# A change to a kernel

A Trainium2 kernel in raw Bass. Each change is traced through the code before it is run; then its result is given, and at the end why.

## The inputs

From the reference program:

~~~python
kernel_name = 'mk_adaln_ffn_d1_seqx_r8_3cc887'
~~~

The reference program's inputs, by name, type and shape:

~~~text
x: float32 [4, 256, 128]
cond_64: float32 [4, 64]
mask_BxS_bf1: bool [4, 256]
L0_cond_g_norm: float32 [128]
L0_cond_Wq: float32 [128, 1024]
L0_cond_Wkv: float32 [128, 128]
L0_cond_q_scale: float32 [64]
L0_cond_k_scale: float32 [64]
L0_cond_null_attn_bias: float32 [16]
L0_cond_w0: float32 [1, 128]
L0_cond_b0: float32 [128]
L0_cond_g0: float32 [128]
L0_cond_w1: float32 [128, 128]
L0_cond_b1: float32 [128]
L0_cond_g1: float32 [128]
L0_cond_w2: float32 [128, 16]
L0_cond_b2: float32 [16]
L0_cond_Wout: float32 [1024, 128]
L0_cond_g_out: float32 [128]
L0_ffn_n1_w: float32 [128]
L0_ffn_n2_w: float32 [128]
L0_ffn_wq: float32 [128, 128]
L0_ffn_wk: float32 [128, 128]
L0_ffn_wv: float32 [128, 128]
L0_ffn_wo: float32 [128, 128]
L0_ffn_qn_w: float32 [8]
L0_ffn_kn_w: float32 [8]
L0_ffn_gate_w: float32 [4, 128]
L0_ffn_e0_up: float32 [256, 128]
L0_ffn_e0_down: float32 [128, 256]
L0_ffn_e1_w1: float32 [256, 128]
L0_ffn_e1_w2: float32 [256, 128]
L0_ffn_e1_down: float32 [128, 256]
L0_ffn_e2_l1: float32 [256, 128]
L0_ffn_e2_l2: float32 [256, 256]
L0_ffn_e2_l3: float32 [256, 256]
L0_ffn_e2_l4: float32 [128, 256]
L0_ffn_e3_down: float32 [128, 128]
L0_ffn_e3_up: float32 [256, 128]
L0_ffn_e3_out: float32 [128, 256]
~~~

## The kernel

This version passes the check below. Parts that the changes do not touch are left out, as marked.

~~~python
from contextlib import ExitStack
import concourse.bass as bass
from concourse import mybir
F32 = mybir.dt.float32
BF16 = mybir.dt.bfloat16
U8 = mybir.dt.uint8
ALU = mybir.AluOpType
ACT = mybir.ActivationFunctionType
AX = mybir.AxisListType
P = 128
B, S, D = 4, 256, 128
T = S // P
H, DH = 16, 64
M = H // 2
HD = D // H
HID = 256
E = 4
SLOT = (0, 1, 0, 0, 1, 0)
PART_STEPS = 8
GROUPS = ((0, 2 * T, 0), (2 * T, T, 3072), (3 * T, T, 3072))
OFF = 32
DN = D - OFF
KEYS = S + 1
GT = 3 * P
EPS = 1.1920929e-07
FAR = 1e30
ROOM = 60.0
C_GN, C_N1, C_N2, C_QS, C_KS, C_NK, C_QN, C_KN = range(8)
R_GO, R_W0, R_B0, R_G0, R_B1, R_G1 = (D * i for i in range(6))
R_QS, R_KS, R_NV = (6 * D + DH * i for i in range(3))
R_QN, R_KN = 6 * D + 3 * DH, 6 * D + 3 * DH + HD
R_ALL = R_KN + HD
A_KK, A_V, A_W1, A_W2 = 0, P, P + DH, 2 * P + DH
A_Q = A_W2 + H
A_O = A_Q + H * DH
A_ALL = A_O + M * D
W_QKV = 0
W_O = W_QKV + 3 * D
W_G = W_O + DN
# ... lines 40 to 47 left out
W_DN = W_U3 + HID
W_ALL = W_DN + E * 2 * DN
def adaln_ffn(nc, x_d, cols_d, rows_d, small_d, mask_d, wa_d, wb_d, out_d):
    with ExitStack() as ctx:
        def sb(name, shape, dt=F32):
            return ctx.enter_context(nc.sbuf_tensor(name, shape, dt))
        def ps(name, shape):
            return ctx.enter_context(nc.psum_tensor(name, shape, F32))
        def sem(name):
            return ctx.enter_context(nc.semaphore(name))
        table_d = nc.dram_tensor("bias_table", (H, GT), F32, kind="Internal").ap()
        qinv_d = nc.dram_tensor("q_inverse_norms", (B, P, S), F32, kind="Internal").ap()
        null_d = nc.dram_tensor("null_weights", (H, S), F32, kind="Internal").ap()
        zinv_d = nc.dram_tensor("softmax_inverse_sums", (B, P, S), F32, kind="Internal").ap()
# ... lines 62 to 174 left out
        banks = ps("banks", [P, 4096])
# ... lines 176 to 181 left out
        names = """ld_x ld_cols ld_rows ld_small ld_mask ld_wa ld_wb
# ... lines 183 to 188 left out
            kf_ready vf_ready ocm_ready qk_chunk qk_x exp_done px_exp px_ready mult_done pv_done z_done o_evac
            zmax_done zinv_ready zinv_stored zinv_spread on_ready y_done y_parts y_stat y_var y_rstd y_norm x2_done
            r_stat r_var r_rstd h2_ready h2_turned hT2_ready qkv_done raw_ready sq2_ready s64_ready r64_ready qkn_ready
            v2_done sq_x_ready p3_dve
            v2f_ready operands_zeroed part_done parts_ready parts_turned operands2_ready qk2_chunk exp2_done pv2_done o2_evac o2_turned ao_ready ao_turned
            aoT_ready wo_done x3_done p4_dve
# ... lines 195 to 198 left out
        def spread_from(dram, b, g, e):
            src = dram[b]
            return bass.AP(tensor=src.tensor, offset=src.offset + (2 * g + e) * S, ap=[[0, DH], [32 * S, 4], [1, S]])
        def nulls_in(e):
            return bass.AP(tensor=null_d.tensor, offset=e * S, ap=[[2 * S, 1], [2 * S, M], [1, S]])
        def tiles(a, b):
            return a[:, bass.ds(T * b, T)]
        def quarter(a, h):
            return a[:, 4 * h:4 * (h + 1)]
        def raw_of(a, i):
            n = GROUPS[i][1]
            return a[:, n * (i // 2):n * (i // 2 + 1)]
        def halves(a, n):
            return a.rearrange("p (a c) -> p a c", a=n)
        @block.sync
        def _(sp):
# ... lines 215 to 221 left out
            def spread_queries(b):
                sp.wait_ge(s["qinv_ready"], b + 1)
                sp.dma_start(qinv_d[b], qin[:, b]).then_inc(s["qinv_stored"], 16)
                sp.wait_ge(s["qinv_stored"], 16 * (b + 1))
                if not isinstance(b, int):
                    sp.wait_ge(s["q_done"], b)
                for g in range(2):
                    for e in range(2):
                        sp.dma_start(spread[DH * e:DH * (e + 1), 4 * g:4 * g + 4], spread_from(qinv_d, b, g, e)).then_inc(s["qinv_spread"], 16)
# ... lines 231 to 264 left out
        def _(pool):
            n = [0]
            def step(ins):
                n[0] += 1
                ins.then_inc(s["zeroed"], 1)
                pool.wait_ge(s["zeroed"], n[0])
            pool.iota(pos[:], pattern=[[P, T]], base=0, channel_multiplier=1,
                      allow_small_or_imprecise_dtypes=True).then_inc(s["pos_ready"], 1)
            for buf, value in ((minus_half, -0.5), (ln_eps, 1e-5), (ident, 0.0), (later, 0.0), (last_row, 0.0), (sum_rows, 0.0),
                               (tri, 1.0), (half_ones, 0.5), (rms_eps, EPS * D)):
                pool.memset(buf[:], value)
            step(pool.memset(xk[:, :, P - 1:P], 0.0))
            pool.affine_select(out=ident[:], in_=ident[:], compare_op=ALU.not_equal, fill=1.0, base=0,
                               pattern=[[-1, P]], channel_multiplier=1)
            pool.affine_select(out=later[:], in_=later[:], compare_op=ALU.is_ge, fill=-FAR, base=0,
                               pattern=[[1, P]], channel_multiplier=-1)
            pool.memset(last_row[:, P - 1:P], 1.0)
            for k in range(4):
                pool.memset(sum_rows[:, k, k:k + 1], 1.0)
            pool.affine_select(out=tri[:], in_=tri[:], compare_op=ALU.is_ge, fill=0.0, base=-1,
                               pattern=[[1, E], [-1, E]], channel_multiplier=0).then_inc(s["consts"], 1)
            def rstd(var, eps, ve_, out, ready, done, count, base):
                pool.wait_ge(ready, base + 1)
                pool.tensor_tensor(ve_, var, eps[:, 0:var.shape[1]], ALU.add).then_inc(count, 1)
                pool.wait_ge(count, base + 1)
                pool.tensor_tensor(out, ve_, minus_half[:, 0:var.shape[1]], ALU.pow).then_inc(done, 1)
            pool.wait_ge(s["consts"], 1)
            rstd(mv_x[:, :, 1], ln_eps, ve_x[:], rs_x[:], s["x_stat"], s["x_rstd"], s["x_var"], 0)
            rstd(bmv[:, :, 1], ln_eps, bve[:], brs[:], s["bias_var"], s["bias_rstd"], s["bias_pool"], 0)
            for buf in (vn, px, table, ebx, zeros, keo, v2f):
                pool.memset(buf[:], 0.0)
            pool.tensor_copy(ident_bf[:], ident[:])
            pool.tensor_copy(later_bf[:], later[:]).then_inc(s["cleared"], 1)
            rstd(bmv[:, :, 1], ln_eps, bve[:], brs[:], s["bias_var"], s["bias_rstd"], s["bias_pool"], 1)
            def queries(b):
                pool.wait_ge(s["qinv_spread"], 64 * (b + 1))
                pool.tensor_tensor(qt[:, b], qt[:, b], spread[:], ALU.mult).then_inc(s["q_done"], 1)
            def operands(b):
                pool.wait_ge(s["keo_done"], 2 * (b + 1))
                pool.wait_ge(s["vn_done"], T)
                pool.wait_ge(s["mask_ready"], 1)
                pool.wait_ge(s["qk_chunk"], 6 * b)
                pool.wait_ge(s["qk_x"], b)
                pool.tensor_copy(kf[:], keo[:, b]).then_inc(s["kf_ready"], 1)
                pool.wait_ge(s["z_done"], 2 * b)
                pool.tensor_copy(vf[:], vn[:, b])
                pool.tensor_tensor(ocm[:], sum_rows[:, None, :, :].to_broadcast([P, 3, 4, 32]),
                                   mask[:, b, :, None, None].to_broadcast([P, 3, 4, 32]), ALU.mult).then_inc(s["vf_ready"], 1)
            def normalised(b):
                pool.wait_ge(s["zinv_spread"], 64 * (b + 1))
                pool.wait_ge(s["o_evac"], 2 * (b + 1))
                pool.wait_ge(s["y_done"], b)
                pool.tensor_tensor(on[:], o_raw[:], spread[:], ALU.mult).then_inc(s["on_ready"], 1)
                rstd(mv[:, :, 1], ln_eps, ve[:], rs[:], s["y_stat"], s["y_rstd"], s["y_var"], b)
            pool.memset(parts[:], 0.0)
            queries(0)
            operands(0)
            with pool.Fori(1, B - 1) as b:
                queries(b)
            operands(1)
            queries(B - 1)
            normalised(0)
            operands(2)
            normalised(1)
            def group_rstd(i):
                n = GROUPS[i][1]
                rstd(sum_sq[:, 0:n], rms_eps, ve_rms[:, 0:n], rs_rms[:, 0:n], s["r_stat"], s["r_rstd"], s["r_var"], i)
            def values2_in_place(b):
                pool.wait_ge(s["pv2_done"], 2 * b)
                pool.tensor_copy(v2f[:, :, :, 0:HD], v2[:, b]).then_inc(s["v2f_ready"], 1)
            operands(B - 1)
            group_rstd(0)
            pool.wait_ge(s["qk_chunk"], 6 * (B - 1))
            pool.memset(qt[:, 1], 0.0).then_inc(s["operands_zeroed"], 1)
            normalised(B - 2)
            group_rstd(1)
            pool.wait_ge(s["v2_done"], 1)
            values2_in_place(0)
            normalised(B - 1)
            group_rstd(2)
            pool.wait_ge(s["v2_done"], 3)
            with pool.Fori(1, B) as b:
                values2_in_place(b)
            for h in range(2):
                rstd(sum_sq[:], rms_eps, ve_rms[:], rs_rms[:], s["f_stat"], s["f_rstd"], s["f_var"], h)
                pool.wait_ge(s["x3_done"], 2 * (h + 1))
                pool.tensor_tensor(quarter(x, h), quarter(x, h), quarter(x2, h), ALU.add).then_inc(s["xs_ready"], 1)
        @block.scalar
        def _(act):
            nc_ = nc.scalar
            def bias_tanh(layer):
                act.wait_ge(s["bias_tanh_in"], layer + 1)
                nc_.activation(ht, hb, ACT.Tanh, scale=0.5).then_inc(s["bias_tanh"], 1)
            def bias_table():
                act.wait_ge(s["bias_top"], 1)
                nc_.activation(table[:, P - 1:P - 1 + S], mb[0:H, S:2 * S], ACT.Exp, bias=top[:, 3:4]).then_inc(s["table_ready"], 1)
                nc_.activation(null_row[:], zeros[0:H, :], ACT.Exp, bias=top[:, 0:1]).then_inc(s["null_ready"], 1)
            def norms(b):
                def queries(g):
                    act.wait_ge(s["q_proj"], 2 * b + g + 1)
                    nc_.activation(qsq[:, 4 * g:4 * g + 4], halves(sc[:, 1024 * g:1024 * (g + 1)], 4), ACT.Square).then_inc(s["qsq_ready"], 1)
                    nc_.copy(qt[:, b, 4 * g:4 * g + 4], halves(sc[:, 1024 * g:1024 * (g + 1)], 4)).then_inc(s["q_raw"], 1)
                queries(0)
                act.wait_ge(s["k_proj"], b + 1)
                nc_.activation(ksq[:, 0:P - 1], oa[:, 0:P - 1], ACT.Square)
                nc_.activation(ksq[:, P:KEYS], oa[:, P:KEYS], ACT.Square).then_inc(s["ksq_ready"], 1)
                act.wait_ge(s["keo_done"], 2 * b)
                nc_.copy(kr[:, 0:P - 1], oa[:, 0:P - 1])
                nc_.copy(kr[:, P:KEYS], oa[:, P:KEYS]).then_inc(s["kr_ready"], 1)
                queries(1)
                if isinstance(b, int):
                    bias_table()
                    nc_.preload_act_table(ACT.Sqrt)
                act.wait_ge(s["kmax_ready"], b + 1)
                nc_.activation(ksr[:], kmx[:], ACT.Sqrt).then_inc(s["ksqrt_ready"], 1)
                act.wait_ge(s["qmax_ready"], b + 1)
                nc_.activation(qsr[:], qmx[:], ACT.Sqrt).then_inc(s["qsqrt_ready"], 1)
            bias_tanh(0)
            act.wait_ge(s["ld_cols"], 16)
            nc_.copy(kr[:, P - 1:P], cols[:, C_NK:C_NK + 1])
            nc_.activation(ksq[:, P - 1:P], cols[:, C_NK:C_NK + 1], ACT.Square)
            bias_tanh(1)
            norms(0)
            nc_.preload_act_table(ACT.Sqrt)
            with act.Fori(1, B) as b:
                norms(b)
            act.wait_ge(s["shifts"], 1)
            nc_.preload_act_table(ACT.Exp)
            def group_read(i):
                first, n, at = GROUPS[i]
                act.wait_ge(s["qkv_done"], i + 1)
                group = halves(banks[:, at:at + 512 * n], n)
                nc_.copy(raw_of(qk_raw, i), group[:, :, 0:2 * D]).then_inc(s["raw_ready"], 1)
                nc_.copy(v2[:, first // T:(first + n) // T].rearrange("p b t h d -> p (b t) (h d)"), group[:, :, 2 * D:3 * D]).then_inc(s["v2_done"], 1)
                act.wait_ge(s["raw_ready"], i + 1)
                nc_.activation(raw_of(sq2, i), raw_of(qk_raw, i), ACT.Square).then_inc(s["sq2_ready"], 1)
            def group_roots(i):
                n = GROUPS[i][1]
                act.wait_ge(s["s64_ready"], i + 1)
                nc_.activation(r64[:, 0:n], v64[:, 0:n], ACT.Sqrt).then_inc(s["r64_ready"], 1)
                nc_.preload_act_table(ACT.Exp)
            def exps(b, last=False):
                def chunk(c):
                    act.wait_ge(s["qk_chunk"], 6 * b + c + 1)
                    if not (isinstance(b, int) and b == 0):
                        act.wait_ge(s["z_done"], 2 * b - 1 + c // 3)
                    nc_.activation(pb[c], sc[:, 1024 * (c % 2):1024 * (c % 2 + 1)], ACT.Exp,
                                   bias=shift1[:, 3:4]).then_inc(s["exp_done"], 1)
                def evacuate(g):
                    act.wait_ge(s["pv_done"], 2 * b + g + 1)
                    act.wait_ge(s["on_ready"], b)
                    nc_.copy(o_raw[:, 4 * g:4 * g + 4], halves(oa, 4)).then_inc(s["o_evac"], 1)
                chunk(0)
                chunk(1)
                act.wait_ge(s["qk_x"], b + 1)
                nc_.activation(px[0:2], mb[0:2, 0:32].rearrange("p (e m q) -> p e m q", e=2, m=M), ACT.Exp,
                               bias=shift1[0:2, 3:4]).then_inc(s["px_exp"], 1)
                chunk(2)
                chunk(3)
                chunk(4)
                evacuate(0)
                chunk(5)
                if last:
                    group_read(0)
                    group_roots(0)
                evacuate(1)
            exps(0)
            with act.Fori(1, B - 1) as b:
                exps(b)
            exps(B - 1, True)
            def chunk2(b, c):
                act.wait_ge(s["qk2_chunk"], 6 * b + c + 1)
                if not (isinstance(b, int) and b == 0):
                    act.wait_ge(s["pv2_done"], 2 * b - 1 + c // 3)
                nc_.activation(pb[c], sc[:, 1024 * SLOT[c]:1024 * (SLOT[c] + 1)], ACT.Exp, bias=shift2[:, 3:4]).then_inc(s["exp2_done"], 1)
            def evacuate2(b, g):
                act.wait_ge(s["pv2_done"], 2 * b + g + 1)
                act.wait_ge(s["o2_turned"], b)
                nc_.copy(o2s[:, g], oa[:, 512 * g:512 * (g + 1)]).then_inc(s["o2_evac"], 1)
            def turned(b):
                act.wait_ge(s["ao_turned"], b + 1)
                nc_.copy(aoT[:], tm[:, 0:S]).then_inc(s["aoT_ready"], 1)
            def second_group(b, group=None):
                chunk2(b, 3)
                if group:
                    group_read(group)
                chunk2(b, 4)
                evacuate2(b, 0)
                chunk2(b, 5)
                evacuate2(b, 1)
                if group:
                    group_roots(group)
            for c in range(3):
                chunk2(0, c)
            second_group(0, 1)
            group_read(2)
            group_roots(2)
            with act.Fori(1, B) as b:
                for c in range(3):
                    chunk2(b, c)
                turned(b - 1)
                second_group(b)
            def unit(b, n, out, func=ACT.Gelu, scale=1.0, width=512):
                act.wait_ge(s["u_done"], 8 * b + n + 1)
                src = sc[:, 512 * (n % 4):512 * (n % 4) + width]
                nc_.activation(out, src if width < 512 else halves(src, 2), func, scale=scale).then_inc(s["u_act"], 1)
            def first_units(b):
                unit(b, 0, h2a)
                unit(b, 1, h3a, width=S)
                act.wait_ge(s["down_done"], 2 * b)
                unit(b, 2, h0)
                unit(b, 3, h2b)
            def last_units(b):
                unit(b, 4, th1, ACT.Tanh, 0.5)
                unit(b, 6, h3b)
                unit(b, 7, h2c)
            nc_.preload_act_table(ACT.Gelu)
            first_units(0)
            turned(B - 1)
            last_units(0)
            act.wait_ge(s["gates"], 7)
            nc_.activation(ga[2][:], lg[:], ACT.Exp).then_inc(s["gate_exp"], 1)
            nc_.preload_act_table(ACT.Gelu)
            with act.Fori(1, B) as b:
                first_units(b)
                last_units(b)
        @block.vector
        def _(dve):
            v = nc.vector
            n = [0]
            def step(ins):
                n[0] += 1
                ins.then_inc(s["bias_dve"], 1)
                dve.wait_ge(s["bias_dve"], n[0])
            def row(r, width=D):
                return rows[:, r:r + width]
            step(v.memset(pair_rows[:], 0.0))
# ... lines 502 to 504 left out
            def bias_stats():
                for t in range(T):
                    last = v.bn_stats(bst[:, t], hb[:, t])
                step(last)
                for t in range(T):
                    last = v.bn_aggr(bmv[:, t], bst[:, t])
                last.then_inc(s["bias_var"], 1)
            def bias_norm(layer, gain):
                dve.wait_ge(s["bias_rstd"], layer + 1)
                for t in range(T):
                    last = v.tensor_scalar(hb[:, t], hb[:, t], bmv[:, t, 0:1], brs[:, t:t + 1], ALU.subtract, ALU.mult)
                step(last)
                v.tensor_tensor(hb, hb, row(gain)[:, None, :].to_broadcast([P, T, D]), ALU.mult).then_inc(s["bias_tanh_in"], 1)
            def bias_silu(layer):
                dve.wait_ge(s["bias_tanh"], layer + 1)
                v.scalar_tensor_tensor(hb, ht, 1.0, hb, ALU.add, ALU.mult).then_inc(s["bias_turn_in"], 1)
            def bias_transposed(layer):
                dve.wait_ge(s["bias_turned"], layer + 1)
                v.tensor_scalar(hT[:], mb[:, 0:S], 0.5, None, ALU.mult).then_inc(s["bias_hT"], 1)
            def transposed(h):
                dve.wait_ge(s["xt_done"], h + 1)
                gain = cols[:, C_GN:C_GN + 1]
                src = halves(sc[:, 512 * h:512 * (h + 1)], T)
                dst = xk[:, T * h:T * (h + 1)]
                v.tensor_scalar(xb[:, T * h:T * (h + 1)], src, gain, None, ALU.mult)
                v.tensor_scalar(dst[:, :, 0:P - 1], src[:, :, P - 2::-1], gain, None, ALU.mult)
                v.tensor_scalar(dst[:, :, P:S], src[:, :, S - 2:P - 2:-1], gain, None, ALU.mult)
                v.tensor_scalar(dst[:, :, S:KEYS], src[:, :, S - 1:S], gain, None, ALU.mult).then_inc(s["xb_ready"], 1)
            def values(h):
                dve.wait_ge(s["v_proj"], h + 1)
                for i in range(T):
                    b, at = T * h + i, 512 * h + 3 * DH * i
                    v.tensor_tensor(vn[:, b, 0:2], halves(oa[:, at:at + 2 * DH], 2), mask[:, b, 0:2, None].to_broadcast([P, 2, DH]), ALU.mult)
                    last = v.tensor_tensor(vn[0:2, b, 2:3], oa[0:2, None, at + 2 * DH:at + 3 * DH], mask[0:2, b, 2:3, None].to_broadcast([2, 1, DH]),
                                           ALU.mult)
                last.then_inc(s["vn_done"], 1)
# ... lines 541 to 611 left out
            def square_sums(first, n, stat):
                part = x2[:, first:first + n]
                v.tensor_tensor(sq_x[:, 0:n], part, part, ALU.mult).then_inc(s["sq_x_ready"], 1)
                n_sq[0] += 1
                dve.wait_ge(s["sq_x_ready"], n_sq[0])
                v.tensor_reduce(sum_sq[:, 0:n, None], sq_x[:, 0:n], AX.X, ALU.add).then_inc(stat, 1)
            def over_rms(first, n, ready):
                v.tensor_tensor(xc[:, first:first + n], x2[:, first:first + n], rs_rms[:, 0:n, None].to_broadcast([P, n, D]),
                                ALU.mult).then_inc(ready, 1)
            def group_sums(i):
                first, n, _ = GROUPS[i]
                dve.wait_ge(s["x2_done"], (first + n) // T)
                square_sums(first, n, s["r_stat"])
            def group_scaled(i):
                first, n, _ = GROUPS[i]
                dve.wait_ge(s["r_rstd"], i + 1)
                over_rms(first, n, s["h2_ready"])
            def group_gain(i):
                n = GROUPS[i][1]
                dve.wait_ge(s["h2_turned"], i + 1)
                v.tensor_scalar(hT2[:, 0:D * n], (zb if i else mb)[:, 0:D * n], cols[:, C_N1:C_N1 + 1], D ** 0.5, ALU.mult, ALU.mult).then_inc(s["hT2_ready"], 1)
            def group_head_sums(i):
                n = GROUPS[i][1]
                dve.wait_ge(s["sq2_ready"], i + 1)
                v.tensor_reduce(s64[:, 0:n], raw_of(sq2, i).rearrange("p t (h d) -> p t h d", d=HD), AX.X, ALU.add).then_inc(s["p3_dve"], 1)
                dve.wait_ge(s["p3_dve"], 2 * i + 1)
                v.tensor_scalar(v64[:, 0:n], s64[:, 0:n], 1.0 / HD, EPS, ALU.mult, ALU.add).then_inc(s["s64_ready"], 1)
            def group_normalised(i):
                first, n, _ = GROUPS[i]
                dve.wait_ge(s["r64_ready"], i + 1)
                v.reciprocal(i64[:, 0:n], r64[:, 0:n]).then_inc(s["p3_dve"], 1)
                dve.wait_ge(s["p3_dve"], 2 * i + 2)
                for w in range(2):
                    last = v.tensor_tensor(qkn[:, w, first:first + n].rearrange("p t (h d) -> p t h d", d=HD),
                                           raw_of(qk_raw, i)[:, :, D * w:D * (w + 1)].rearrange("p t (h d) -> p t h d", d=HD),
                                           i64[:, 0:n, H * w:H * (w + 1), None].to_broadcast([P, n, H, HD]), ALU.mult)
                last.then_inc(s["qkn_ready"], 1)
                dve.wait_ge(s["qkn_ready"], i + 1)
            def weigh(b, tail, last=False):
                def chunk(c):
                    g, k = divmod(c, 3)
                    dve.wait_ge(s["exp_done"], 6 * b + c + 1)
                    if k < 2:
                        p, w = pb[c].rearrange("p (e m i) -> p e m i", e=2, m=2), eb0[:, :, 4 * g + 2 * k:4 * g + 2 * k + 2]
                    else:
                        p, w = pb[c].rearrange("p (e m i) -> p e m i", e=2, m=4), eb1[:, :, 4 * g:4 * g + 4]
                    v.tensor_tensor(p, p, w, ALU.mult).then_inc(s["mult_done"], 1)
# ... lines 659 to 674 left out
                if last:
                    group_normalised(0)
                    split(0)
                elif tail:
                    norm_y(b - 1)
                dve.wait_ge(s["z_done"], 2 * b + 2)
                v.tensor_scalar(zmx[:], zb[:, 0:S], 1e-37, None, ALU.max).then_inc(s["zmax_done"], 1)
                dve.wait_ge(s["zmax_done"], b + 1)
                dve.wait_ge(s["zinv_stored"], 16 * b)
                v.reciprocal(zin[:], zmx[:]).then_inc(s["zinv_ready"], 1)
            def norm_y(b):
                dve.wait_ge(s["y_done"], b + 1)
                for t in range(T):
                    last = v.bn_stats(st[:, t], mb[:, S + D * t:S + D * (t + 1)])
                last.then_inc(s["y_parts"], 1)
                dve.wait_ge(s["consts"], 1)
                dve.wait_ge(s["y_parts"], b + 1)
                for t in range(T):
                    last = v.bn_aggr(mv[:, t], st[:, t])
                last.then_inc(s["y_stat"], 1)
                dve.wait_ge(s["y_rstd"], b + 1)
                for t in range(T):
                    last = v.tensor_scalar(yn[:, t], mb[:, S + D * t:S + D * (t + 1)], mv[:, t, 0:1], rs[:, t:t + 1], ALU.subtract, ALU.mult)
                last.then_inc(s["y_norm"], 1)
                dve.wait_ge(s["y_norm"], b + 1)
                v.tensor_tensor(tiles(x2, b), yn[:], row(R_GO)[:, None, :].to_broadcast([P, T, D]), ALU.mult).then_inc(s["x2_done"], 1)
            v.memset(v2f[:, :, :, HD:HD + 1], 1.0).then_inc(s["p4_dve"], 1)
            def split(b):
# ... lines 703 to 705 left out
                def part(ins):
                    ins.then_inc(s["part_done"], 1)
                    n[0] += 1
                    return n[0]
                def after(i):
                    dve.wait_ge(s["part_done"], PART_STEPS * b + i)
                def times(a, n):
                    return a[:, :, None, :].to_broadcast([P, T * H, n, HD])
                dve.wait_ge(s["parts_turned"], 2 * b)
                k_scaled = part(v.tensor_tensor(kg, k, gain2[:, None, :].to_broadcast([P, T * H, HD]), ALU.mult))
                q1 = part(v.tensor_copy(pq[:, :, 0:3], times(q, 3)))
                after(k_scaled)
                k1 = part(v.tensor_copy(pk[:, :, 2:5], times(kg, 3)))
                after(q1)
                q_less_1 = part(v.tensor_tensor(rest[:, 1], q, pq[:, :, 0], ALU.subtract))
                after(k1)
                k_less_1 = part(v.tensor_tensor(rest[:, 2], kg, pk[:, :, 2], ALU.subtract))
                after(q_less_1)
                q2 = part(v.tensor_copy(pq[:, :, 3:6:2], times(rest[:, 1], 2)))
                after(k_less_1)
                k2 = part(v.tensor_copy(pk[:, :, 1:6:4], times(rest[:, 2], 2)))
                after(q2)
                part(v.tensor_tensor(pq[:, :, 4], rest[:, 1], pq[:, :, 3], ALU.subtract))
                after(k2)
                v.tensor_tensor(pk[:, :, 0], rest[:, 2], pk[:, :, 1], ALU.subtract).then_inc(s["parts_ready"], 1)
                assert n[0] == PART_STEPS
            weigh(0, False)
            with dve.Fori(1, B - 1) as b:
                weigh(b, True)
            weigh(B - 1, True, True)
            def operands_out(b, g):
                dve.wait_ge(s["parts_turned"], 2 * b + g + 1)
                v.tensor_copy(qT2[:, 4 * g:4 * g + 4], halves(turned_bf[:, 0:1024], 4))
                for e in range(2):
                    r = slice(DH * e, DH * (e + 1))
                    last = v.tensor_copy(kT2[r, e, 4 * g:4 * g + 4], halves(turned_bf[r, 1024:2048], 4))
                last.then_inc(s["operands2_ready"], 1)
            def weighted_outputs(b):
                dve.wait_ge(s["o2_turned"], b + 1)
                view = tm.rearrange("p (n r k) -> p n r k", n=2 * 4, r=4)
                v.reciprocal(rz2[:], view[:, :, :, HD:HD + 1]).then_inc(s["p4_dve"], 1)
                dve.wait_ge(s["p4_dve"], b + 2)
                v.tensor_tensor(ao[:].rearrange("p t (g r d) -> p (t g) r d", g=4, r=4), view[:, :, :, 0:HD],
                                rz2[:].to_broadcast([P, 2 * 4, 4, HD]), ALU.mult).then_inc(s["ao_ready"], 1)
            def add_attention(b):
                dve.wait_ge(s["wo_done"], b + 1)
                v.tensor_tensor(tiles(x2, b)[:, :, OFF:D], tiles(x2, b)[:, :, OFF:D],
                                halves(tm[:, 512:512 + T * DN], T), ALU.add).then_inc(s["x3_done"], 1)
            dve.wait_ge(s["operands_zeroed"], 1)
            operands_out(0, 0)
            operands_out(0, 1)
            split(1)
            norm_y(B - 2)
            group_sums(1)
            operands_out(1, 0)
            group_scaled(1)
            group_gain(1)
            norm_y(B - 1)
            group_sums(2)
            operands_out(1, 1)
            group_scaled(2)
            group_head_sums(1)
            group_gain(2)
            group_normalised(1)
            split(2)
            group_head_sums(2)
            group_normalised(2)
            for b in range(1, B - 1):
                weighted_outputs(b - 1)
                operands_out(b + 1, 0)
                add_attention(b - 1)
                operands_out(b + 1, 1)
                if b + 2 < B:
                    split(b + 2)
            weighted_outputs(B - 2)
            add_attention(B - 2)
            def gate_inputs(h, turned, logits):
                dve.wait_ge(s["x3_done"], 2 * h + 2)
                square_sums(4 * h, 4, s["f_stat"])
                dve.wait_ge(s["f_rstd"], h + 1)
                over_rms(4 * h, 4, s["f_ready"])
                dve.wait_ge(s["f_turned"], h + 1)
                v.tensor_scalar(xfT[:, 2 * h:2 * h + 2], halves(turned, 2), cols[:, C_N2:C_N2 + 1], D ** 0.5, ALU.mult, ALU.mult).then_inc(s["xfT_ready"], 1)
                dve.wait_ge(s["gate_done"], h + 1)
                v.tensor_copy(quarter(lg, h), halves(logits, 4)).then_inc(s["lg_ready"], 1)
            def silu_expert(b):
                dve.wait_ge(s["u_act"], 7 * b + 5)
                v.scalar_tensor_tensor(si1, th1, 1.0, halves(sc[:, 0:512], 2), ALU.add, ALU.mult).then_inc(s["silu_a"], 1)
                dve.wait_ge(s["silu_a"], b + 1)
                dve.wait_ge(s["u_done"], 8 * b + 6)
                dve.wait_ge(s["down_done"], 2 * b)
                v.tensor_tensor(h1, si1, halves(sc[:, 512:1024], 2), ALU.mult).then_inc(s["h1_ready"], 1)
            gate_inputs(0, sc[:, 0:512], oa[:, 512:512 + 4 * E])
            weighted_outputs(B - 1)
            silu_expert(0)
            add_attention(B - 1)
            gate_inputs(1, zb, mb[:, 0:4 * E])
            m = [0]
            def gate(ins):
                m[0] += 1
                ins.then_inc(s["gates"], 1)
                dve.wait_ge(s["gates"], m[0])
            NT = B * T
            dve.wait_ge(s["lg_ready"], 2)
            clean, num, prob, sel, wts, isn = ga
# ... lines 811 to 835 left out
            def add_experts(b):
                for t in range(T):
                    dve.wait_ge(s["down_done"], 2 * b + t + 1)
                    for i in range(E):
                        dst = x[:, T * b + t, OFF:D]
                        last = v.scalar_tensor_tensor(dst, oa[:, 512 * t + DN * i:512 * t + DN * (i + 1)],
                                                      wts[:, T * b + t, i:i + 1], dst, ALU.mult, ALU.add)
                        last.then_inc(s["res_part"], 1)
                        dve.wait_ge(s["res_part"], 8 * b + 4 * t + i + 1)
                v.tensor_copy(g1[3][:, 0:1], g1[0][:, 0:1]).then_inc(s["res_done"], 1)
# ... lines 846 to 851 left out
        def _(pe):
            mm, turn = nc.tensor.matmul, nc.tensor.transpose
            def bias_turn(layer):
                pe.wait_ge(s["bias_turn_in"], layer + 1)
                for t in range(T):
                    last = turn(mb[:, D * t:D * (t + 1)], hb[:, t], ident[:])
                last.then_inc(s["bias_turned"], 1)
            def values_of(h):
                pe.wait_ge(s["xb_ready"], h + 1)
                wv = wa[:, A_V:A_V + DH]
                for i in range(T):
                    xkb, at = xk[:, T * h + i], 512 * h + 3 * DH * i
                    mm(oa[:, at:at + DH], xkb[:, 0:P], wv, start=True, stop=False)
                    mm(oa[:, at:at + DH], last_row[:], rows[0:1, R_NV:R_NV + DH], start=False, stop=True)
                    mm(oa[:, at + DH:at + 2 * DH], xkb[:, P:2 * P], wv, start=True, stop=True)
                    last = mm(oa[0:2, at + 2 * DH:at + 3 * DH], xkb[:, S - 1:KEYS], wv, start=True, stop=True)
                last.then_inc(s["v_proj"], 1)
# ... lines 869 to 883 left out
            def project(b):
                def queries(g):
                    if not (isinstance(b, int) and b == 0):
                        pe.wait_ge(s["q_raw"], 2 * b - 1 + g)
                    for m in range(4 * g, 4 * g + 4):
                        last = mm(sc[:, S * m:S * (m + 1)], wa[:, A_Q + P * m:A_Q + P * (m + 1)], xb[:, b], start=True, stop=True)
                    last.then_inc(s["q_proj"], 1)
                def query_sums(g):
                    pe.wait_ge(s["qsq_ready"], 2 * b + g + 1)
                    for r in range(4):
                        last = mm(zb[32 * r:32 * (r + 1), 0:S], pair_rows[:, g], qsq[:, 4 * g + r], start=(g == 0), stop=(g == 1))
                    last.then_inc(s["qss_done"], 1)
# ... lines 896 to 913 left out
            def scores(b, c):
                g, k = divmod(c, 3)
                if not (isinstance(b, int) and 6 * b + c < 2):
                    pe.wait_ge(s["exp_done"], 6 * b + c - 1)
                for e in range(2):
                    if k < 2:
                        m0 = 4 * g + 2 * k
                        lhs, rhs = kf[:, e, 0:P], qt[:, b, m0:m0 + 2]
                    else:
                        lhs, rhs = kf[:, e, P:2 * P], qt[:, b, 4 * g:4 * g + 4, P:S]
                    out = sc[:, 1024 * (c % 2) + 512 * e:1024 * (c % 2) + 512 * (e + 1)]
                    last = mm(out.rearrange("p (m i) -> p m i", m=rhs.shape[1]), lhs, rhs, start=True, stop=True)
                last.then_inc(s["qk_chunk"], 1)
            def extra_scores(b):
                if not (isinstance(b, int) and b < 2):
                    pe.wait_ge(s["y_norm"], b - 1)
                for e in range(2):
                    last = mm(mb[0:2, 16 * e:16 * (e + 1)].rearrange("p (m q) -> p m q", q=2), kf[:, e, S - 1:KEYS],
                              qt[:, b, :, P - 1:S:P], start=True, stop=True)
                last.then_inc(s["qk_x"], 1)
            def values(b, g):
                pe.wait_ge(s["mult_done"], 6 * b + 3 * g + 3)
                pe.wait_ge(s["px_ready"], b + 1)
                pe.wait_ge(s["vf_ready"], b + 1)
                pe.wait_ge(s["o_evac"], 2 * b + g)
                late = pb[3 * g + 2].rearrange("p (e m i) -> p e m i", e=2, m=4)
                for k in range(2):
                    for part in range(3):
                        for e in range(2):
                            out = oa[DH * e:DH * (e + 1), 512 * k:512 * (k + 1)]
                            by_pair = out.rearrange("p (m i) -> p m i", m=2)
                            if part == 0:
                                rhs = pb[3 * g + k][:, 512 * e:512 * (e + 1)]
                            elif part == 1:
                                out, rhs = by_pair[:, :, P:S], late[:, e, 2 * k:2 * k + 2]
                            else:
                                out, rhs = by_pair[:, :, P - 1:S:P], px[:, e, 4 * g + 2 * k:4 * g + 2 * k + 2]
                            last = mm(out, vf[:, part], rhs, start=(part == 0), stop=(part == 2))
                last.then_inc(s["pv_done"], 1)
            def sums(b, g):
                if g == 0:
                    pe.wait_ge(s["zmax_done"], b)
                late = pb[3 * g + 2].rearrange("p (e m i) -> p e m i", e=2, m=4)
                for e in range(2):
                    for part in range(3):
                        for r in range(4):
                            out = zb[32 * r:32 * (r + 1), 0:S]
                            if part == 0:
                                rhs = pb[3 * g + r // 2][:, 512 * e + S * (r % 2):512 * e + S * (r % 2 + 1)]
                            elif part == 1:
                                out, rhs = out[:, P:S], late[:, e, r]
                            else:
                                out, rhs = out[:, P - 1:S:P], px[:, e, 4 * g + r]
                            last = mm(out, ocm[:, part, 2 * g + e], rhs, start=(g == 0 and e == 0 and part == 0),
                                      stop=(g == 1 and e == 1 and part == 2), skip_group_check=True)
                last.then_inc(s["z_done"], 1)
            def out_product(b):
                pe.wait_ge(s["on_ready"], b + 1)
                for t in range(T):
                    for m in range(M):
                        last = mm(mb[:, S + D * t:S + D * (t + 1)], on[:, m, P * t:P * (t + 1)],
                                  wa[:, A_O + D * m:A_O + D * (m + 1)], start=(m == 0), stop=(m == M - 1))
                last.then_inc(s["y_done"], 1)
            def turn2(i):
                first, n, _ = GROUPS[i]
                pe.wait_ge(s["h2_ready"], i + 1)
                for t in range(n):
                    last = turn((zb if i else mb)[:, D * t:D * (t + 1)], xc[:, first + t], ident[:])
                last.then_inc(s["h2_turned"], 1)
            def project2(i):
                _, n, at = GROUPS[i]
                pe.wait_ge(s["hT2_ready"], i + 1)
                for t in range(n):
                    last = mm(banks[:, at + 512 * t:at + 512 * t + 3 * D], hT2[:, P * t:P * (t + 1)], wb[:, W_QKV:W_QKV + 3 * D], start=True, stop=True)
                last.then_inc(s["qkv_done"], 1)
            def attend(b, tail, last=False):
                pe.wait_ge(s["q_done"], b + 1)
                pe.wait_ge(s["kf_ready"], b + 1)
                scores(b, 0)
                scores(b, 1)
                extra_scores(b)
                scores(b, 2)
                scores(b, 3)
                scores(b, 4)
                if last:
                    pe.wait_ge(s["px_exp"], b + 1)
                    turn2(0)
                values(b, 0)
                scores(b, 5)
                sums(b, 0)
                if last:
                    pe.wait_ge(s["ld_wb"], 16)
                    pe.wait_ge(s["exp_done"], 6 * b + 6)
                    project2(0)
                if tail:
                    out_product(b - 1)
                values(b, 1)
                sums(b, 1)
            pe.wait_ge(s["q_raw"], 2 * B)
            attend(0, False)
            with pe.Fori(1, B - 1) as b:
                attend(b, True)
            attend(B - 1, True, True)
            def turn_parts(b, g):
                pe.wait_ge(s["parts_ready"], b + 1)
                if not (isinstance(b, int) and b == 0):
                    pe.wait_ge(s["exp2_done"], 6 * b - 4 + 3 * g)
                elif g:
                    pe.wait_ge(s["operands2_ready"], 1)
                for w in range(2):
                    by_token = parts[:, w].rearrange("p (t h) s d -> p t (h s d)", t=T)
                    for m in range(4):
                        for t in range(T):
                            at = 1024 * w + S * m + P * t
                            last = turn(turned_bf[:, at:at + P], by_token[:, t, P * (4 * g + m):P * (4 * g + m + 1)], ident_bf[:])
                last.then_inc(s["parts_turned"], 1)
            def scores2(b, c, following=True):
                g, k = divmod(c, 3)
                start = isinstance(b, int) and b == 0
                if c == 0:
                    pe.wait_ge(s["operands2_ready"], 2 * b + 1)
                    if not start:
                        pe.wait_ge(s["exp2_done"], 6 * b)
                elif c == 1:
                    pe.wait_ge(s["operands2_ready"], 2 * b + 2)
                elif c == 4 and following:
                    pe.wait_ge(s["operands2_ready"], 2 * b + 3)
                else:
                    pe.wait_ge(s["exp2_done"], 6 * b + {2: 1, 3: 3, 4: 2, 5: 4}[c])
                at = 1024 * SLOT[c]
                n = 4 if k < 2 else 8
                wide = 1024 // n
                for i in range(n):
                    m, e = divmod(8 * g + (4 * k if k < 2 else 0) + i, 2)
                    if k < 2:
                        lhs, rhs = kT2[:, e, m, 0:P], qT2[:, m]
                    else:
                        lhs, rhs = kT2[:, e, m, P:S], qT2[:, m, P:S]
                    mm(sc[:, at + wide * i:at + wide * (i + 1)], lhs, rhs, start=(i % (n // 2) == 0), stop=False, skip_group_check=True)
                for j in range(2):
                    bank = halves(sc[:, at + 512 * j:at + 512 * (j + 1)], n // 2)
                    last = mm(bank[:, :, 0:P], ident_bf[:], later_bf[:, None, :].to_broadcast([P, n // 2, P]), start=False, stop=True,
                              skip_group_check=True)
                last.then_inc(s["qk2_chunk"], 1)
            def values2(b, g):
                pe.wait_ge(s["exp2_done"], 6 * b + 3 * g + 3)
                pe.wait_ge(s["v2f_ready"], b + 1)
                pe.wait_ge(s["p4_dve"], 1)
                if not (isinstance(b, int) and b == 0):
                    pe.wait_ge(s["o2_evac"], 2 * b - 1 + g)
                for k in range(2):
                    for part in range(2):
                        for r in range(4):
                            out = oa[32 * r:32 * (r + 1), 512 * g + S * k:512 * g + S * (k + 1)]
                            if part == 0:
                                rhs = pb[3 * g + k][:, S * r:S * (r + 1)]
                            else:
                                out, rhs = out[:, P:S], pb[3 * g + 2][:, P * (4 * k + r):P * (4 * k + r + 1)]
                            last = mm(out, v2f[:, part, 8 * g + 4 * k + r], rhs, start=(k == 0 and part == 0), stop=(part == 1),
                                      skip_group_check=True)
                last.then_inc(s["pv2_done"], 1)
            def turn_outputs(b):
                pe.wait_ge(s["v2_done"], 3)
                pe.wait_ge(s["o2_evac"], 2 * (b + 1))
                if not (isinstance(b, int) and b == 0):
                    pe.wait_ge(s["x3_done"], b)
                for t in range(T):
                    for k in range(4):
                        last = turn(tm[:, 512 * t + P * k:512 * t + P * (k + 1)], o2s[:, k // 2, S * (k % 2) + P * t:S * (k % 2) + P * (t + 1)], ident[:])
                last.then_inc(s["o2_turned"], 1)
            def turn_back(b):
                pe.wait_ge(s["ao_ready"], b + 1)
                for t in range(T):
                    last = turn(tm[:, P * t:P * (t + 1)], ao[:, t], ident[:])
                last.then_inc(s["ao_turned"], 1)
            def out_product2(b):
                pe.wait_ge(s["aoT_ready"], b + 1)
                for t in range(T):
                    last = mm(tm[:, 512 + DN * t:512 + DN * (t + 1)], aoT[:, P * t:P * (t + 1)], wb[:, W_O:W_O + DN], start=True, stop=True)
                last.then_inc(s["wo_done"], 1)
            def attend2(b, tail, following):
                scores2(b, 0)
                scores2(b, 1)
                if tail:
                    turn_outputs(b - 1)
                scores2(b, 2)
                if following:
                    turn_parts(b + 1, 0)
                if tail:
                    turn_back(b - 1)
                scores2(b, 3)
                if not tail:
                    turn2(1)
                values2(b, 0)
                if not tail:
                    project2(1)
                scores2(b, 4, following)
                if tail:
                    out_product2(b - 1)
                else:
                    pe.wait_ge(s["v2_done"], 2)
                    out_product(B - 1)
                scores2(b, 5)
                if following:
                    turn_parts(b + 1, 1)
                values2(b, 1)
            pe.wait_ge(s["v2_done"], 1)
            turn_parts(0, 0)
            turn_parts(0, 1)
            attend2(0, False, True)
            turn2(2)
            project2(2)
            with pe.Fori(1, B - 1) as b:
                attend2(b, True, True)
            attend2(B - 1, True, False)
            def gate(h, turned, logits):
                pe.wait_ge(s["f_ready"], h + 1)
                for t in range(4):
                    last = turn(turned[:, D * t:D * (t + 1)], xc[:, 4 * h + t], ident[:])
                last.then_inc(s["f_turned"], 1)
                pe.wait_ge(s["xfT_ready"], h + 1)
                for t in range(4):
                    last = mm(logits[:, E * t:E * (t + 1)], xfT[:, 2 * h + t // 2, P * (t % 2):P * (t % 2 + 1)], wb[:, W_G:W_G + E],
                              start=True, stop=True)
                last.then_inc(s["gate_done"], 1)
            def layer(n, w, src, outs=2):
                chunks = len(src)
                for o in range(outs):
                    for i, part in enumerate(src):
                        last = mm(sc[:, 512 * (n % 4) + S * o:512 * (n % 4) + S * (o + 1)],
                                  wb[:, w + HID * i + P * o:w + HID * i + P * (o + 1)], part, start=(i == 0), stop=(i == chunks - 1))
                last.then_inc(s["u_done"], 1)
            def first_layers(b):
                xin = [xfT[:, b]]
                pe.wait_ge(s["silu_a"], b)
                layer(0, W_L1, xin)
                pe.wait_ge(s["h1_ready"], b)
                layer(1, W_D3, xin, 1)
                pe.wait_ge(s["u_act"], 7 * b)
                layer(2, W_E0, xin)
                pe.wait_ge(s["u_act"], 7 * b + 1)
                layer(3, W_L2, [h2a[:, 0], h2a[:, 1]])
            def last_layers(b):
                xin = [xfT[:, b]]
                layer(4, W_E11, xin)
                pe.wait_ge(s["u_act"], 7 * b + 2)
                layer(5, W_E12, xin)
                pe.wait_ge(s["u_act"], 7 * b + 3)
                layer(6, W_U3, [h3a])
                pe.wait_ge(s["u_act"], 7 * b + 4)
                layer(7, W_L3, [h2b[:, 0], h2b[:, 1]])
            def down(b):
                pe.wait_ge(s["h1_ready"], b + 1)
                pe.wait_ge(s["u_act"], 7 * b + 7)
                pe.wait_ge(s["res_done"], b)
                for t in range(T):
                    for i, h in enumerate((h0, h1, h2c, h3b)):
                        for k in range(2):
                            w = W_DN + (2 * i + k) * DN
                            last = mm(oa[:, 512 * t + DN * i:512 * t + DN * (i + 1)], h[:, k, P * t:P * (t + 1)], wb[:, w:w + DN],
                                      start=(k == 0), stop=(k == 1))
                    last.then_inc(s["down_done"], 1)
# ... lines 1176 to 1191 left out
def kernel(**a):
# ... lines 1193 to 1199 left out
    def chunks(w):
        return np.concatenate([w[i:i + P] for i in range(0, w.shape[0], P)], axis=1)
    cols = np.stack([c["g_norm"], f["n1_w"], f["n2_w"], np.tile(c["q_scale"], 2), np.tile(c["k_scale"], 2),
                     np.tile(cond[0], 2), np.tile(f["qn_w"], H), np.tile(f["kn_w"], H)], axis=1)
# ... lines 1204 to 1220 left out
    arrays = {f"in_{k}": np.ascontiguousarray(v) for k, v in arrays.items()}
    nc = bacc.Bacc("TRN2", target_bir_lowering=False, num_devices=1)
    ins = [nc.dram_tensor(k, v.shape, mybir.dt.from_np(v.dtype), kind="ExternalInput").ap() for k, v in arrays.items()]
    out = nc.dram_tensor("out", (B * S, D), F32, kind="ExternalOutput").ap()
# ... lines 1225 to 1228 left out
~~~

## The check

Each version is built for the chip and then run in the instruction-level simulator with its race detector on. The run must end, and the outputs must be finite and agree with the reference within bounds. A version can fail by a data race, a semaphore race, a deadlock, NaN or inf, wrong values, a read of memory that it has not written, or a refusal by the build. The simulator fills memory that was never written with NaN and refuses most reads of bytes that still belong to an earlier tile. The race detector takes semaphore waits and drains, with what follows from them, as order. Queue order serves between TensorE's matmuls and transposes, except in the row-tile case below; on another engine it does not order a compute instruction's write after an earlier compute instruction's read, whatever the distance. It also counts as data races, when nothing orders them, two engines on one PSUM bank and 32-partition quadrant, reads included; two matmuls from different row tiles of one tiling mode into one bank and quadrant; and two Pool instructions in which different Q7 cores both read or both write the same 16 partitions, the cores being counted from each operand's start partition. A wait on an engine's compute instruction covers its earlier compute instructions. Most reads of SBUF or PSUM bytes last written under another tensor's name are refused, padding included.

## Change 1, to the kernel above

~~~diff
--- before.py
+++ after.py
@@ -315,6 +315,7 @@
                 pool.wait_ge(s["o_evac"], 2 * (b + 1))
                 pool.wait_ge(s["y_done"], b)
                 pool.tensor_tensor(on[:], o_raw[:], spread[:], ALU.mult).then_inc(s["on_ready"], 1)
+            def rstd_of_y(b):
                 rstd(mv[:, :, 1], ln_eps, ve[:], rs[:], s["y_stat"], s["y_rstd"], s["y_var"], b)
             pool.memset(parts[:], 0.0)
             queries(0)
@@ -324,8 +325,10 @@
             operands(1)
             queries(B - 1)
             normalised(0)
+            rstd_of_y(0)
             operands(2)
             normalised(1)
+            rstd_of_y(1)
             def group_rstd(i):
                 n = GROUPS[i][1]
                 rstd(sum_sq[:, 0:n], rms_eps, ve_rms[:, 0:n], rs_rms[:, 0:n], s["r_stat"], s["r_rstd"], s["r_var"], i)
@@ -337,10 +340,12 @@
             pool.wait_ge(s["qk_chunk"], 6 * (B - 1))
             pool.memset(qt[:, 1], 0.0).then_inc(s["operands_zeroed"], 1)
             normalised(B - 2)
+            rstd_of_y(B - 2)
             group_rstd(1)
+            normalised(B - 1)
             pool.wait_ge(s["v2_done"], 1)
             values2_in_place(0)
-            normalised(B - 1)
+            rstd_of_y(B - 1)
             group_rstd(2)
             pool.wait_ge(s["v2_done"], 3)
             with pool.Fori(1, B) as b:
@@ -446,11 +451,11 @@
                 nc_.copy(aoT[:], tm[:, 0:S]).then_inc(s["aoT_ready"], 1)
             def second_group(b, group=None):
                 chunk2(b, 3)
-                if group:
-                    group_read(group)
                 chunk2(b, 4)
                 evacuate2(b, 0)
                 chunk2(b, 5)
+                if group:
+                    group_read(group)
                 evacuate2(b, 1)
                 if group:
                     group_roots(group)
@@ -759,8 +764,8 @@
             group_sums(1)
             operands_out(1, 0)
             group_scaled(1)
+            norm_y(B - 1)
             group_gain(1)
-            norm_y(B - 1)
             group_sums(2)
             operands_out(1, 1)
             group_scaled(2)
@@ -982,6 +987,9 @@
                 last.then_inc(s["h2_turned"], 1)
             def project2(i):
                 _, n, at = GROUPS[i]
+                if i:
+                    pe.wait_ge(s["y_norm"], B)
+                    pe.wait_ge(s["v2_done"], i)
                 pe.wait_ge(s["hT2_ready"], i + 1)
                 for t in range(n):
                     last = mm(banks[:, at + 512 * t:at + 512 * t + 3 * D], hT2[:, P * t:P * (t + 1)], wb[:, W_QKV:W_QKV + 3 * D], start=True, stop=True)
@@ -1091,6 +1099,9 @@
                 for t in range(T):
                     last = mm(tm[:, 512 + DN * t:512 + DN * (t + 1)], aoT[:, P * t:P * (t + 1)], wb[:, W_O:W_O + DN], start=True, stop=True)
                 last.then_inc(s["wo_done"], 1)
+            def last_out_product():
+                pe.wait_ge(s["y_norm"], B - 1)
+                out_product(B - 1)
             def attend2(b, tail, following):
                 scores2(b, 0)
                 scores2(b, 1)
@@ -1102,27 +1113,34 @@
                 if tail:
                     turn_back(b - 1)
                 scores2(b, 3)
-                if not tail:
-                    turn2(1)
                 values2(b, 0)
-                if not tail:
-                    project2(1)
                 scores2(b, 4, following)
                 if tail:
                     out_product2(b - 1)
-                else:
-                    pe.wait_ge(s["v2_done"], 2)
-                    out_product(B - 1)
                 scores2(b, 5)
                 if following:
                     turn_parts(b + 1, 1)
                 values2(b, 1)
+            def first_attend2():
+                scores2(0, 0)
+                scores2(0, 1)
+                scores2(0, 2)
+                turn_parts(1, 0)
+                scores2(0, 3)
+                values2(0, 0)
+                last_out_product()
+                scores2(0, 4)
+                turn2(1)
+                scores2(0, 5)
+                turn_parts(1, 1)
+                project2(1)
+                values2(0, 1)
+                turn2(2)
+                project2(2)
             pe.wait_ge(s["v2_done"], 1)
             turn_parts(0, 0)
             turn_parts(0, 1)
-            attend2(0, False, True)
-            turn2(2)
-            project2(2)
+            first_attend2()
             with pe.Fori(1, B - 1) as b:
                 attend2(b, True, True)
             attend2(B - 1, True, False)
~~~

### Trace

1. Hunks in diff order.
   - Pool: `normalised(b)` loses its `rstd` call, which becomes `rstd_of_y(b)` (`mv`, `ve`, `rs`, `y_stat`, `y_rstd`, `y_var`).
   - Pool calls: `rstd_of_y` follows `normalised` for 0, 1 and 2. `normalised(3)` moves ahead of `values2_in_place(0)`, and `rstd_of_y(3)` follows that.
   - ACT `second_group`: `group_read(1)` moves from after chunk 3 to after chunk 5.
   - DVE: `norm_y(3)` moves ahead of `group_gain(1)` (`mb`, `zb`, `hT2`).
   - PE `project2(i)`, i > 0: new waits `y_norm` 4 and `v2_done` i.
   - PE `last_out_product`: waits `y_norm` 3, then writes `mb` cols 256:512.
   - PE `attend2` loses its first-batch branches. `first_attend2` spells them out in another order, including `turn2(2)` and `project2(2)`. The removed block also held `pe.wait_ge(s["v2_done"], 2)`.

2. Does the Pool split deadlock? `normalised(3)` waits `zinv_spread` 256, `o_evac` 8 and `y_done` 3. The third `y_done` comes from `out_product(2)` in `attend(3)`, and `o_evac` 8 is ACT's last evacuation there. The DMA code behind `zinv_spread` is left out, but its b = 3 inputs all belong to `attend(3)`. Before it, `rstd_of_y(2)` needs `y_stat` 3 from DVE's `norm_y(2)`, which follows `split(1)`. `group_rstd(1)` needs `r_stat` 2 from `group_sums(1)`, which follows `norm_y(2)`. None of these needs PE's `values2(0, 0)`, whose `v2f_ready` 1 Pool supplies later. No cycle here.

3. Is the `y_var` count still right? The calls run with b = 0, 1, 2, 3 in order, each waiting `base + 1`. `r_var` keeps 0, 1, 2. Both counts match. `on` is rewritten by `normalised(3)` only after `y_done` 3, so the previous reader has finished.

4. PE first trip. `scores2(0,0..2)`, then `turn_parts(1, 0)` waits `parts_ready` 2 and `exp2_done` 2. `scores2(0,3)` waits `exp2_done` 3, and `values2(0,0)` waits `exp2_done` 3, `v2f_ready` 1 and `p4_dve` 1. `last_out_product` waits `y_norm` 3 (DVE `norm_y(2)`) and `on_ready` 4 (Pool). All suppliers are reachable. `y_norm` 3 also covers DVE's read of batch 2's y in `mb`, so overwriting `mb` there is ordered.

5. `scores2(0,4)` waits only `operands2_ready` 3. Is its slot free? SLOT[4] = 1, last read by the exp of chunk 1. `operands_out(1,0)` follows `parts_turned` 3, which PE issued after `exp2_done` 2. That closes it. `turn_parts(1,1)` waits `exp2_done` 6 - 4 + 3 = 5, and ACT reaches chunk 4 without first waiting on a projection. This also holds.

6. DVE: after `group_scaled(1)` (`h2_ready` 2), `norm_y(3)` needs `y_done` 4, issued by PE before `scores2(0,4)`, and `y_rstd` 4, issued by Pool after `values2_in_place(0)`. Then `group_gain(1)` waits `h2_turned` 2, from `turn2(1)` before `scores2(0,5)`. No circle.

7. Is `project2(1)` safe? It writes `banks` 3072:3456 and 3584:3968, that is, both upper banks. The y in `mb` was read before `y_norm` 4, and the turned `zb` was read before `hT2_ready` 2. Both are waited for. The new `v2_done` 1 also holds.

8. ACT: chunks 3 and 4, `evacuate2(0,0)`, chunk 5, then `group_read(1)` waits `qkv_done` 2. It reads `banks[:, 3072:4096]` in two copies, `raw_ready` and then `v2_done` 2. PE's order after `project2(1)` is `values2(0, 1)`, `turn2(2)`, `project2(2)`. What orders `turn2(2)` after that read?

9. `turn2(2)` writes `zb[:, 0:256]`. The aliases of `zb`, `mb`, `sc` and `oa` are in left-out lines, but the printed uses fix the layout well enough. Group 0's projection at 0 takes four banks where `sc` (2048 columns) is used. `oa` spans 1024 more, leaving the two banks from 3072 for `zb` and `mb`. Whichever is first, group 1's output starts in both banks, so columns 0:256 of `zb` lie inside it.

10. Waits of PE between `project2(1)` and `turn2(2)`:
   - `values2(0,1)`: `exp2_done` 6, incremented by chunk 5, which ACT issues before `group_read(1)`. `v2f_ready` 1 and `p4_dve` 1 are earlier. `o2_evac` is skipped for b = 0.
   - `turn2(2)`: `pe.wait_ge(s["h2_ready"], 3)` only.

   Could `h2_ready` 3 imply the read? It comes from DVE's `group_scaled(2)`. DVE gets there through `norm_y(3)`, `group_gain(1)`, `group_sums(2)` and `operands_out(1, 1)` (`parts_turned` 4, before `project2(1)`). It also needs `r_rstd` 3 from Pool. Pool's `group_rstd(2)` stands before `pool.wait_ge(s["v2_done"], 3)` and after only `v2_done` 1. DVE's first wait on the group 1 read, `sq2_ready` 2 in `group_head_sums(1)`, comes after `group_scaled(2)`. No path carries `raw_ready` 2 or `v2_done` 2.

11. The added `pe.wait_ge(s["v2_done"], i)` gives `v2_done` 2 for i = 2, but inside `project2(2)`, after `turn2(2)` has been issued. The earlier code had `v2_done` 2 before `out_product(B - 1)`, well ahead of `turn2(2)`, and that wait was removed with its block. Hence PE's transposes into a bank of group 1's projection are unordered against ACT's two copies from it. The Trainium skill's PSUM page states that a TensorE write and a ScalarE read on one bank and quadrant collide. It is also a write over bytes still to be read.

12. Remaining places. `project2(2)` itself waits `v2_done` 2 and `hT2_ready` 3. ACT's `group_roots(1)` needs `s64_ready` 2, which DVE gives before `group_gain(2)`, so no deadlock arises there. `turn_outputs(0)` later waits `v2_done` 3. No new operand is illegal, as all shapes are reused.

13. Weighing: the waits form no cycle and the counts agree. The missing order of step 10 exists on every schedule, because no chain of waits supplies it. The race detector should report it whether or not the values are damaged. Wrong values are possible but would come second. Forecast: a data race between `turn2(2)` and `group_read(1)`.

Verdict before the run: it fails with a data race (chance of passing: 5 in 100).

### Result

The version failed with a data race.

~~~text
PsumBankConflict: PSUM bank conflict (core 0): PE WRITE(banks) and the earlier Activation READ(banks) both use PSUM bank 6, partitions 0-31, and nothing orders them: the earlier instruction is Activation instruction #95 and engine PE is only synchronized with Activation instructions through #93.
Prior Instruction I-575 : ACT TensorCopy out=[dt.float32@qt_set+1536:[[8192, 128], [1, 256]]] in=[dt.float32@banks_set+3328:[[4096, 128], [512, 2], [1, 128]]]  update:S[v2_done]++1
Current Instruction I-2142 :  PE Matmult wait:S[h2_ready]>=3 out=[dt.float32@banks_set+3072:[[4096, 128], [1, 128]]] in=[dt.float32@ident_set:[[128, 128], [1, 128]], dt.float32@xc_set+768:[[1024, 128], [1, 128]]] start_tensor_calc=True stop_tensor_calc=True is_transpose=True tile_size=(128, 128) tile_position=(0, 0) 
~~~

## Trying a fix

Steps 10 and 11 found this fault: I-2142 is `turn2(2)`, writing from column 3072 in bank 6; Activation #95 (I-575) is `group_read(1)`'s second copy, ending in `v2_done`. PE is ordered only through #93. `v2_done` 2 must be waited for before `turn2(2)`; `project2(2)` asks too late.

~~~diff
--- before.py
+++ after.py
@@ -1136,4 +1136,5 @@
                 project2(1)
                 values2(0, 1)
+                pe.wait_ge(s["v2_done"], 2)
                 turn2(2)
                 project2(2)
~~~

The wait covers both of ACT's copies from group 1's banks before PE writes bank 6 again. It cannot close a circle: `group_read(1)` needs chunk 5 and `qkv_done` 2, and PE has issued `scores2(0, 5)` and `project2(1)` by then. `evacuate2(0, 1)` comes later on ACT. No count changes. `turn2(1)` follows group 0's projection, likely in other banks. What remains is a second fault in buffers whose aliases are left out. Chance of passing: 88 in 100.

The patched version passed the check.

The pass confirms that the missing order was the only fault the check could find. It does not test the wait without the change's other hunks, and the patched version was not run on a chip. The patch cures the fault. It gives up the overlap of `turn2(2)` with ACT's two copies of group 1, and makes `project2(2)`'s own `v2_done` wait redundant. The wait could also stand inside `turn2`. The try's "likely in other banks" can be settled: `GROUPS` puts group 0's projection at columns 0 to 2047, and the first run's message puts `turn2`'s output for a later group at column 3072.

## Why change 1 failed

The rule comes from the check and from the Trainium skill's PSUM page: two engines on one bank and 32-partition quadrant need an order, even at different columns. Before the change, the `v2_done` 2 wait ahead of `out_product(B - 1)` gave it.

A chip could be harmed too: that page reports `PSUM_COLLISION` and wrong reads when the accesses overlap, and a transpose ahead of the `raw_ready` copy would replace columns that it still has to read.

The trace in hindsight. The forecast was right. Steps 8, 10 and 11 decided it, and they hold. Step 9 inferred the place of `zb` from its printed uses, since its alias is left out; the message confirms 3072, bank 6. Step 5 calls the exp of chunk 1 the last reader of slot 1. The alias of `turned_bf` is left out, but the waits of `turn_parts` and `scores2` suggest that it shares that slot, and then the last reader is DVE's `operands_out(1, 0)`. The wait for `operands2_ready` 3 covers that read as well, so the step's conclusion stands. Step 2 leaned on unseen DMA code behind `zinv_spread`. The patched version's pass, which leaves every other reordering in place, bears out for the checker that the waits form no cycle and that the reused slots in steps 4 to 7 are ordered. Whether values would have been damaged was not run.

To carry over. When a PSUM read moves later, or a wait that ordered it moves or goes, find the next access by another engine to that bank and quadrant, here a transpose before the matmul. Check that a wait, or a chain of waits, orders the read before that access.
